# Sharing the weight-rounding pass of the quantised expert layers between the scalar and vector engines

A Trainium2 kernel in raw Bass, reviewed for correctness before it was run.

## The reference

~~~python
import numpy as np
import jax
import jax.numpy as jnp
def _softmax(x, axis=-1):
    return jax.nn.softmax(x, axis=axis)
def _gelu(x):
    return jax.nn.gelu(x, approximate=True)
def _silu(x):
    return jax.nn.silu(x)
def _sigmoid(x):
    return jax.nn.sigmoid(x)
def _layernorm(x, axis=-1, eps=1e-05):
    m = jnp.mean(x, axis=axis, keepdims=True)
    v = jnp.var(x, axis=axis, keepdims=True)
    return (x - m) / jnp.sqrt(v + eps)
def _scatter_add(tgt, idx, src, axis=0):
    return tgt.at[idx].add(src)
def _segment_sum(src, seg, n):
    return jax.ops.segment_sum(src, seg, n)
kernel_name = 'mk_decoder_postln_d1_seqx_r8_a633b9'
def setup_inputs(seed: int=0):
    np.random.seed(seed)
    _w = jnp.asarray
    def _rec_inputs():
        import jax
        import jax.numpy as jnp
        _rk = jax.random.key(seed)
        x = -0.000125 + 0.9999 * jax.random.normal(jax.random.fold_in(_rk, 1), (4, 256, 256), jnp.float32)
        _lenS = 256 - jax.random.randint(jax.random.fold_in(_rk, 7), (4,), 0, max(1, 256 // 4) + 1, jnp.int32)
        _lenS2 = 256 - jax.random.randint(jax.random.fold_in(_rk, 8), (4,), 0, max(1, 256 // 4) + 1, jnp.int32)
        fside_BxS2xS2_0 = -3.05549e-07 + 0.0199987 * jax.random.normal(jax.random.fold_in(_rk, 11), (4, 256, 256), jnp.float32)
        _ctx_1024P = jax.random.normal(jax.random.fold_in(_rk, 12), (4, 16, 128), jnp.float32)
        _ctx_1024c = jax.random.dirichlet(jax.random.fold_in(_rk, 512), 0.3 * jnp.ones((16,), jnp.float32), (4, 256))
        _ctx_1024t = jnp.einsum('bsk,bkd->bsd', _ctx_1024c, _ctx_1024P)
        _ctx_1024t = _ctx_1024t * jax.lax.rsqrt(jnp.mean(jnp.square(_ctx_1024t)) + 1e-12) * 0.953939
        ctx_1024 = 6.82029e-06 + 0.0200006 * (_ctx_1024t + 0.3 * jax.random.normal(jax.random.fold_in(_rk, 612), (4, 256, 128), jnp.float32))
        return (x, fside_BxS2xS2_0, ctx_1024)
    x, fside_BxS2xS2_0, ctx_1024 = _rec_inputs()
    def _L0_attn_setup():
        import jax, jax.numpy as jnp
        import numpy as np
        BLOCK = 32
        NUM_HEADS = 16
        HEAD_DIM = 128
        FP4_GRID = jnp.array([0.0, 0.5, 1.0, 1.5, 2.0, 3.0, 4.0, 6.0], dtype=jnp.float32)
        def quantize_to_mxfp4(w, block_size=BLOCK):
            D, F = w.shape
            blocks = w.reshape(D // block_size, block_size, F)
            amax = jnp.max(jnp.abs(blocks), axis=1)
            e = jnp.floor(jnp.log2(jnp.maximum(amax, 1e-12) / 6.0))
            scale = jnp.exp2(e)
            v = blocks / scale[:, None, :]
            idx = jnp.argmin(jnp.abs(jnp.abs(v)[..., None] - FP4_GRID), axis=-1)
            codes = jnp.sign(v) * FP4_GRID[idx]
            return (codes.reshape(D, F).astype(jnp.float32), scale.astype(jnp.float32))
        def _mxfp4_matmul(x, codes, scales, block_size=BLOCK):
            w = codes * jnp.repeat(scales, block_size, axis=0)
            return x @ w
        key = jax.random.key(seed)
        ks = jax.random.split(key, 9)
        B, S, D = (2, 256, 256)
        feat = NUM_HEADS * HEAD_DIM
        x = jax.random.normal(ks[0], (B, S, D), dtype=jnp.float32)
        def make_w(k, din, dout):
            w = jax.random.normal(k, (din, dout), dtype=jnp.float32) * (1.0 / np.sqrt(din))
            return quantize_to_mxfp4(w, BLOCK)
        wq_codes, wq_scales = make_w(ks[1], D, feat)
        wk_codes, wk_scales = make_w(ks[2], D, feat)
        wv_codes, wv_scales = make_w(ks[3], D, feat)
        wo_codes, wo_scales = make_w(ks[4], feat, D)
        bq = jnp.zeros((feat,), jnp.float32)
        bk = jnp.zeros((feat,), jnp.float32)
        bv = jnp.zeros((feat,), jnp.float32)
        bo = jnp.zeros((D,), jnp.float32)
        return {'x': x, 'wq_codes': wq_codes, 'wq_scales': wq_scales, 'bq': bq, 'wk_codes': wk_codes, 'wk_scales': wk_scales, 'bk': bk, 'wv_codes': wv_codes, 'wv_scales': wv_scales, 'bv': bv, 'wo_codes': wo_codes, 'wo_scales': wo_scales, 'bo': bo}
    _L0_attn_all = _L0_attn_setup()
    _L0_attn_in = {k: v for k, v in _L0_attn_all.items() if k in ('wq_codes', 'wq_scales', 'bq', 'wk_codes', 'wk_scales', 'bk', 'wv_codes', 'wv_scales', 'bv', 'wo_codes', 'wo_scales', 'bo')}
    del _L0_attn_all
    def _L0_xattn_setup():
        import jax, jax.numpy as jnp
        import numpy as np
        EPS = 1e-06
        QMAX = 127.0
        def _smooth_quant_linear(x, w):
            amax_x = jnp.max(jnp.abs(x), axis=0)
            amax_w = jnp.max(jnp.abs(w), axis=0)
            s = jnp.sqrt(jnp.maximum(amax_x, EPS) / jnp.maximum(amax_w, EPS))
            s = jnp.maximum(s, EPS)
            xs = x / s
            ws = w * s
            x_scale = jnp.maximum(jnp.max(jnp.abs(xs), axis=-1, keepdims=True), EPS) / QMAX
            w_scale = jnp.maximum(jnp.max(jnp.abs(ws), axis=-1, keepdims=True), EPS) / QMAX
            x_q = jnp.clip(jnp.round(xs / x_scale), -QMAX, QMAX)
            w_q = jnp.clip(jnp.round(ws / w_scale), -QMAX, QMAX)
            return x_q @ w_q.T * x_scale * w_scale.T
        def _expert_forward(xe, guw, dw):
            h = _smooth_quant_linear(xe, guw)
            gate, up = jnp.split(h, 2, axis=-1)
            a = jax.nn.silu(gate) * up
            return _smooth_quant_linear(a, dw)
        key = jax.random.key(seed)
        k1, k2, k3 = jax.random.split(key, 3)
        E, T, D, I = (8, 256, 256, 128)
        x = jax.random.normal(k1, (E, T, D), dtype=jnp.float32)
        gate_up_weight = jax.random.normal(k2, (E, 2 * I, D), dtype=jnp.float32) * 0.02
        down_weight = jax.random.normal(k3, (E, D, I), dtype=jnp.float32) * 0.02
        return {'x': x, 'gate_up_weight': gate_up_weight, 'down_weight': down_weight}
    _L0_xattn_all = _L0_xattn_setup()
    _L0_xattn_in = {k: v for k, v in _L0_xattn_all.items() if k in ()}
    del _L0_xattn_all
    def _L0_ffn_setup():
        import jax, jax.numpy as jnp
        import numpy as np
        TOP_K = 2
        key = jax.random.key(seed)
        ks = jax.random.split(key, 7)
        B, S, H = (2, 256, 256)
        E, A, NS = (8, 64, 2048)
        x = jax.random.normal(ks[0], (B, S, H), jnp.float32)
        gate_w = jax.random.normal(ks[1], (E, H), jnp.float32) * 0.01
        W = jax.random.normal(ks[2], (H, H), jnp.float32) * 0.02
        atoms = jax.random.normal(ks[3], (A, NS), jnp.float32) * 0.02
        expert_atom_weights = jax.random.normal(ks[4], (E, A), jnp.float32) * 0.1
        importance = jax.random.normal(ks[5], (E, NS), jnp.float32) * 0.1
        mask_idx = jax.random.randint(ks[6], (NS,), 0, H * H, jnp.int32)
        return dict(x=x, gate_w=gate_w, W=W, atoms=atoms, expert_atom_weights=expert_atom_weights, importance=importance, mask_idx=mask_idx)
    _L0_ffn_all = _L0_ffn_setup()
    _L0_ffn_in = {k: v for k, v in _L0_ffn_all.items() if k in ('gate_w', 'W', 'atoms', 'expert_atom_weights', 'importance', 'mask_idx')}
    del _L0_ffn_all
    return {'x': x, 'fside_BxS2xS2_0': fside_BxS2xS2_0, 'ctx_1024': ctx_1024, 'L0_attn_wq_codes': _L0_attn_in['wq_codes'], 'L0_attn_wq_scales': _L0_attn_in['wq_scales'], 'L0_attn_bq': _L0_attn_in['bq'], 'L0_attn_wk_codes': _L0_attn_in['wk_codes'], 'L0_attn_wk_scales': _L0_attn_in['wk_scales'], 'L0_attn_bk': _L0_attn_in['bk'], 'L0_attn_wv_codes': _L0_attn_in['wv_codes'], 'L0_attn_wv_scales': _L0_attn_in['wv_scales'], 'L0_attn_bv': _L0_attn_in['bv'], 'L0_attn_wo_codes': _L0_attn_in['wo_codes'], 'L0_attn_wo_scales': _L0_attn_in['wo_scales'], 'L0_attn_bo': _L0_attn_in['bo'], 'L0_ffn_gate_w': _L0_ffn_in['gate_w'], 'L0_ffn_W': _L0_ffn_in['W'], 'L0_ffn_atoms': _L0_ffn_in['atoms'], 'L0_ffn_expert_atom_weights': _L0_ffn_in['expert_atom_weights'], 'L0_ffn_importance': _L0_ffn_in['importance'], 'L0_ffn_mask_idx': _L0_ffn_in['mask_idx']}
def reference(x, fside_BxS2xS2_0, ctx_1024, L0_attn_wq_codes, L0_attn_wq_scales, L0_attn_bq, L0_attn_wk_codes, L0_attn_wk_scales, L0_attn_bk, L0_attn_wv_codes, L0_attn_wv_scales, L0_attn_bv, L0_attn_wo_codes, L0_attn_wo_scales, L0_attn_bo, L0_ffn_gate_w, L0_ffn_W, L0_ffn_atoms, L0_ffn_expert_atom_weights, L0_ffn_importance, L0_ffn_mask_idx):
    import jax
    import jax.numpy as jnp
    def _L0_attn_ref(x, wq_codes, wq_scales, bq, wk_codes, wk_scales, bk, wv_codes, wv_scales, bv, wo_codes, wo_scales, bo):
        import jax, jax.numpy as jnp
        import numpy as np
        BLOCK = 32
        NUM_HEADS = 16
        HEAD_DIM = 128
        FP4_GRID = jnp.array([0.0, 0.5, 1.0, 1.5, 2.0, 3.0, 4.0, 6.0], dtype=jnp.float32)
        def quantize_to_mxfp4(w, block_size=BLOCK):
            D, F = w.shape
            blocks = w.reshape(D // block_size, block_size, F)
            amax = jnp.max(jnp.abs(blocks), axis=1)
            e = jnp.floor(jnp.log2(jnp.maximum(amax, 1e-12) / 6.0))
            scale = jnp.exp2(e)
            v = blocks / scale[:, None, :]
            idx = jnp.argmin(jnp.abs(jnp.abs(v)[..., None] - FP4_GRID), axis=-1)
            codes = jnp.sign(v) * FP4_GRID[idx]
            return (codes.reshape(D, F).astype(jnp.float32), scale.astype(jnp.float32))
        def _mxfp4_matmul(x, codes, scales, block_size=BLOCK):
            w = codes * jnp.repeat(scales, block_size, axis=0)
            return x @ w
        B, S, D = x.shape
        q = _mxfp4_matmul(x, wq_codes, wq_scales) + bq
        k = _mxfp4_matmul(x, wk_codes, wk_scales) + bk
        v = _mxfp4_matmul(x, wv_codes, wv_scales) + bv
        q = q.reshape(B, S, NUM_HEADS, HEAD_DIM)
        k = k.reshape(B, S, NUM_HEADS, HEAD_DIM)
        v = v.reshape(B, S, NUM_HEADS, HEAD_DIM)
        scores = jnp.einsum('bqhd,bkhd->bhqk', q, k) / jnp.sqrt(jnp.float32(HEAD_DIM))
        attn = jax.nn.softmax(scores, axis=-1)
        out = jnp.einsum('bhqk,bkhd->bqhd', attn, v).reshape(B, S, NUM_HEADS * HEAD_DIM)
        return _mxfp4_matmul(out, wo_codes, wo_scales) + bo
    def _L0_xattn_ref(x, gate_up_weight, down_weight):
        import jax, jax.numpy as jnp
        import numpy as np
        EPS = 1e-06
        QMAX = 127.0
        def _smooth_quant_linear(x, w):
            amax_x = jnp.max(jnp.abs(x), axis=0)
            amax_w = jnp.max(jnp.abs(w), axis=0)
            s = jnp.sqrt(jnp.maximum(amax_x, EPS) / jnp.maximum(amax_w, EPS))
            s = jnp.maximum(s, EPS)
            xs = x / s
            ws = w * s
            x_scale = jnp.maximum(jnp.max(jnp.abs(xs), axis=-1, keepdims=True), EPS) / QMAX
            w_scale = jnp.maximum(jnp.max(jnp.abs(ws), axis=-1, keepdims=True), EPS) / QMAX
            x_q = jnp.clip(jnp.round(xs / x_scale), -QMAX, QMAX)
            w_q = jnp.clip(jnp.round(ws / w_scale), -QMAX, QMAX)
            return x_q @ w_q.T * x_scale * w_scale.T
        def _expert_forward(xe, guw, dw):
            h = _smooth_quant_linear(xe, guw)
            gate, up = jnp.split(h, 2, axis=-1)
            a = jax.nn.silu(gate) * up
            return _smooth_quant_linear(a, dw)
        return jax.vmap(_expert_forward)(x, gate_up_weight, down_weight)
    def _L0_ffn_ref(x, gate_w, W, atoms, expert_atom_weights, importance, mask_idx):
        import jax, jax.numpy as jnp
        import numpy as np
        TOP_K = 2
        B, S, H = x.shape
        xt = x.reshape(-1, H)
        logits = jnp.clip(xt @ gate_w.T, -50.0, 50.0)
        top_w, top_idx = jax.lax.top_k(logits, TOP_K)
        rw = jax.nn.softmax(top_w, axis=-1)
        deltas = jax.nn.softmax(expert_atom_weights, axis=-1) @ atoms
        weighted = deltas * jax.nn.sigmoid(importance)
        rows = mask_idx // H
        cols = mask_idx % H
        vals = jnp.einsum('tk,tks->ts', rw, weighted[top_idx])
        xg = xt[:, cols]
        contrib = jax.ops.segment_sum((xg * vals).T, rows, num_segments=H)
        out = xt @ W.T + contrib.T
        return out.reshape(B, S, H)
    x = _layernorm(x + _L0_attn_ref(x, L0_attn_wq_codes, L0_attn_wq_scales, L0_attn_bq, L0_attn_wk_codes, L0_attn_wk_scales, L0_attn_bk, L0_attn_wv_codes, L0_attn_wv_scales, L0_attn_bv, L0_attn_wo_codes, L0_attn_wo_scales, L0_attn_bo), axis=-1)
    x = _layernorm(x + _L0_xattn_ref(x, fside_BxS2xS2_0, ctx_1024), axis=-1)
    x = _layernorm(x + _L0_ffn_ref(x, L0_ffn_gate_w, L0_ffn_W, L0_ffn_atoms, L0_ffn_expert_atom_weights, L0_ffn_importance, L0_ffn_mask_idx), axis=-1)
    return x
_drawn_inputs = setup_inputs
def setup_inputs(seed=0):
    import zlib
    import numpy as np
    out = dict(_drawn_inputs(seed))
    spreads = {'L0_attn_bq': (0.0, 0.8),
     'L0_attn_bk': (0.0, 2.0),
     'L0_attn_bv': (0.0, 0.1),
     'L0_attn_bo': (0.0, 0.1)}
    factors = {'fside_BxS2xS2_0': 5.531,
     'ctx_1024': 5.352,
     'L0_attn_wq_scales': 3.311,
     'L0_attn_wk_scales': 3.317,
     'L0_attn_wv_scales': 2.973,
     'L0_ffn_gate_w': 22.375,
     'L0_ffn_atoms': 8.0,
     'L0_ffn_expert_atom_weights': 8.0,
     'L0_ffn_importance': 44.034}
    for name, (base, spread) in spreads.items():
        noise = np.random.default_rng([zlib.crc32(name.encode()), seed]).standard_normal(out[name].shape)
        drawn = base * np.exp(spread * noise) if base else spread * noise
        out[name] = jnp.asarray(drawn.astype(out[name].dtype))
    for name, factor in factors.items():
        out[name] = (out[name] * factor).astype(out[name].dtype)
    return out
~~~

## The kernel before

This version passed the check below.

Parts that the change does not touch are left out, as marked.

~~~python
from contextlib import ExitStack
import concourse.bass as bass
from concourse import mybir
F32 = mybir.dt.float32
F32R = mybir.dt.float32r
ALU = mybir.AluOpType
ACT = mybir.ActivationFunctionType
AX = mybir.AxisListType
P = 128
B, S, D = 4, 256, 256
HEADS, HD, BLK = 16, 128, 32
T = B * S
TILES = T // P
KT = D // P
PAIRS = HEADS // 2
STEPS = 2 * B
SCALE = float(HD) ** -0.5
I32, U32, BF16 = mybir.dt.int32, mybir.dt.uint32, mybir.dt.bfloat16
EXPERTS, ATOMS, NS = 8, 64, 2048
NS_TILES = NS // P
TABLE_ROWS = D * D + P
SETUP_DONE = 3
QK_SLOT = [0, 2, 3, 4, 5, 6, 8, 10]
V_SLOT = {0: 1, 5: 7, 6: 9, 7: 11}
UNITS = 12
# ... lines 26 to 36 left out
def attention(nc, x, w, bias_rows, moe, kept):
    with ExitStack() as ctx:
        def sb(name, shape, dt=F32):
            return ctx.enter_context(nc.sbuf_tensor(name, shape, dt))
        def ps(name, shape, dt=F32):
            return ctx.enter_context(nc.psum_tensor(name, shape, dt))
        def sem(name):
            return ctx.enter_context(nc.semaphore(name))
# ... lines 45 to 136 left out
        LOADS = [10, 5, 10, 5]
        def weight_parts(g, i):
# ... lines 139 to 142 left out
            return (z[g // 2][:, :, :, :].rearrange("p a b c -> p (a b c)") for z in (wqk_hi, wqk_lo))
        def within(i, t, ahead, count=STEPS * PAIRS):
            return not isinstance(i, int) or 0 <= STEPS * i + t + ahead < count
        def value_unit(i, t):
# ... lines 147 to 151 left out
        def _(sp):
            sp.dma_start(xrow, x.rearrange("b (s p) d -> p (b s) d", p=P)).then_inc(x_loaded, 16)
            def load(p, blocks=range(4)):
                for g in blocks:
                    if not isinstance(p, int) or p > 0:
                        sp.wait_ge(w_lo[g], p)
                    if g == 3:
                        codes, scales = w[6], w[7]
                        src = codes[bass.ds(p * 256, 256), :].rearrange("(k p) f -> p k f", p=P)
                        sp.dma_start(code[g][:, :].rearrange("p (k f) -> p k f", k=2), src).then_inc(w_loaded[g], 16)
                        rows = scales[bass.ds(p * 8, 8), :].rearrange("(k b) f -> b k f", k=2)
                        for b in range(4):
# ... lines 164 to 189 left out
        def _(pool):
# ... lines 191 to 195 left out
            for dst, src in ((idx_16, idx.rearrange("(t s) -> t s", s=P)), (mix, expert_atoms)):
                pool.dma_start(dst, src).then_inc(small_loaded, 16)
            for dst, src in ((idx_row, idx.rearrange("(a n) -> a n", a=1).broadcast_to([P, NS])),
                             (atoms_sb, atoms)):
                pool.dma_start(dst, src).then_inc(setup_loaded, 16)
            pool.memset(before, 1.0).then_inc(masks_ready, 1)
            pool.iota(spare_i, pattern=[[0, 1]], base=D * D, channel_multiplier=1).then_inc(masks_ready, 1)
# ... lines 203 to 205 left out
            def scatter(i, half):
# ... lines 207 to 215 left out
                pool.indirect_dma_start(
                    out=table, out_offset=bass.IndirectOffsetOnAxis(ap=tile_place[:, 0:1], axis=0),
                    in_=tile_rows[:, :], in_offset=None, compute_op=ALU.add).then_inc(scattered, 16)
            def multiply(g, i):
                pool.wait_ge(w_loaded[g], 16 * LOADS[g] * (i + 2))
                pool.tensor_tensor(code[g][:, :], code[g][:, :], scal[g][:, :], ALU.mult).then_inc(w_made[g], 1)
            def make_low(g, i):
                hi, lo = weight_parts(g, i)
                hold(pool, w_hi[g], i + 2, pool_passed)
                pool.tensor_tensor(lo, code[g][:, :], hi.bitcast(F32), ALU.subtract).then_inc(w_lo[g], 1)
            def step(i, t):
# ... lines 227 to 241 left out
                if within(i, t, 1):
                    hold(pool, rinv_ready, n + 2, pool_passed)
                    k = (t + 1) % 2
                    for q in range(2):
                        pool.tensor_scalar(prob[k][:, q, :], prob[k][:, q, :], rinv[k][:, q:q + 1], 1.0,
                                           ALU.mult, ALU.mult).then_inc(prob_ready, 1)
            def setup(t):
                if t == 4:
# ... lines 250 to 423 left out
        def _(dve):
# ... lines 425 to 432 left out
            def then(ins):
                count[0] += 1
                ins.then_inc(setup_step, 1)
                dve.wait_ge(setup_step, count[0])
            dve.wait_ge(small_loaded, 32)
            dve.tensor_copy(idx_16f, idx_16).then_inc(idx_float, 1)
# ... lines 439 to 449 left out
            then(dve.reciprocal(mix_s[:, 2:3], mix_s[:, 1:2]))
            dve.tensor_scalar(mix, mix, mix_s[:, 2:3], None, ALU.mult).then_inc(mix_ready, 1)
            def duplicates_first():
                then(dve.tensor_tensor(earlier, same, before.unsqueeze(1).broadcast_to([P, NS_TILES, P]), ALU.mult))
# ... lines 454 to 459 left out
            def setup(t):
# ... lines 461 to 470 left out
                elif t == 5:
                    dve.wait_ge(setup_pe, 4)
                    dve.tensor_tensor(scaled, op[0][:, 0:NS_TILES * EXPERTS], gates, ALU.mult)\
                       .then_inc(setup_dve, 1)
                elif t == 7:
                    dve.wait_ge(setup_pe, 5)
                    dve.tensor_copy(summed[:, :], op[1][:, 0:NS_TILES * EXPERTS]).then_inc(setup_dve, 1)
            def store_o(i, t, m, c):
# ... lines 479 to 481 left out
                dve.tensor_scalar(ot[:, bass.ds(head * T + b * S, S)], op[c % 2][:, 0:S],
                                  bias[:, bass.ds(2 * HEADS + head, 1)], None, ALU.add).then_inc(o_stored, 1)
            def step(i, t):
                n = STEPS * i + t
                if within(i, t, 2):
# ... lines 487 to 489 left out
                    dve.wait_ge(rowmax_ready, n + 3)
                    dve.tensor_scalar(negmax[k][:, :], rowmax[k][:, :], -SCALE, None, ALU.mult)\
                       .then_inc(negmax_ready, 1)
                if within(i, t, 5):
# ... lines 494 to 499 left out
                    dve.scalar_tensor_tensor(qk_lo[par][:, m, cols], proj[QK_SLOT[t] % 2][:, :],
                                             bias[:, bass.ds(m * HEADS + head, 1)],
                                             qk_hi[par][:, m, cols].bitcast(F32),
                                             ALU.add, ALU.subtract).then_inc(proj_lo, 1)
                if within(i, t, 1):
                    k = (t + 1) % 2
                    dve.wait_ge(exp_done, n + 2)
                    dve.reciprocal(rinv[k][:, :], rowsum[k][:, :]).then_inc(rinv_ready, 1)
                if within(i, t, 0):
                    dve.wait_ge(pt_hi_ready, n + 1)
# ... lines 510 to 526 left out
EPS_LN, EPS_Q, QMAX = 1e-5, 1e-6, 127.0
ROUND = 1.5 * 2.0 ** 23
INNER = 128
TB = S // P
NB = 2
NT = NB * TB
GROUPS = B // NB
HG, RING = 4, 4
UPB = TB * HEADS // HG
WIDE = EXPERTS * D
CHUNKS = WIDE // 512
CLIP = 50.0
LINKS = [("prep", None, "dve", (2, 3), ()),
# ... lines 540 to 551 left out
         ("x2", "dve", "act", (2, 3), ("q2", "row2")),
         ("gate", "act", "dve", (0, 1, 2, 3), ("mm2", "x2"))]
def count_links():
    counted, feeds, reads = {}, {"dve": 0, "act": 0}, {"dve": 0, "act": 0}
# ... lines 556 to 565 left out
def layers(nc, x, bo, guw, dw, gate_w, w_ffn, table, out, kept):
    ident, ot, wo_hi, wo_lo = kept
    links = count_links()
    with ExitStack() as ctx:
        def sb(name, shape, dt=F32):
            return ctx.enter_context(nc.sbuf_tensor(name, shape, dt))
        def sem(name):
            return ctx.enter_context(nc.semaphore(name))
# ... lines 574 to 586 left out
        raw = [region(WIDE) for k in range(KT)]
        def per_group(name, count, width, dt=F32):
            size = count * width * (2 if dt is BF16 else 4) // 4
            late = [region(size) for g in range(1, GROUPS)]
            late = [(a.bitcast(dt) if dt is not F32 else a).rearrange("p (n d) -> p n d", n=count) for a in late]
            return [sb(name, [P, count, width], dt)[:, :, :]] + late
        def small(name, width, dt=F32):
            return [sb(f"{name}{g}", [P, width], dt)[:, :] for g in range(GROUPS)]
# ... lines 595 to 604 left out
        row = per_group("row", NB, D)
        hidden = per_group("hidden", NT, 2 * INNER)
        gate, act_sb = per_group("gate", NT, INNER), per_group("act_sb", NT, INNER)
        x2t_hi, x2t_lo = ([z[:, g * NB * KT:(g + 1) * NB * KT, :] for g in range(GROUPS)] for z in (wo_hi, wo_lo))
        result = xb
        w_rows, g_rows = hidden[0], row[0][0:EXPERTS, 0, :]
        amax_w, amax_d, amax_x = small("amax_w", NB * KT), small("amax_d", NB), small("amax_x", NB * KT)
        inv_amax_w, inv_amax_d = small("inv_amax_w", NB * KT), small("inv_amax_d", NB)
        smooth, unsmooth = small("smooth", NB * KT), small("unsmooth", NB * KT)
        x_scale, w_scale = small("x_scale", NT), small("w_scale", NT)
        inv = [[sb(f"inv{g}_{k}", [P, NT])[:, :] for k in range(2)] for g in range(GROUPS)]
        round_bias = sb("round_bias", [P, 1])
        st = [sb(f"st{g}", [P, NT, 6]) for g in range(GROUPS)]
# ... lines 618 to 625 left out
        banks = [ctx.enter_context(nc.psum_tensor(f"banks{g}", [P, 4, 512], F32)) for g in range(GROUPS)]
# ... lines 627 to 639 left out
        pow_in, pow_out = sem("pow_in"), sem("pow_out")
        round_in, round_out = sem("round_in"), sem("round_out")
        x2t_hi_ready, x2t_ready = sem("x2t_hi_ready"), sem("x2t_ready")
        f_ready = [sem(f"f_ready{g}") for g in range(GROUPS)]
# ... lines 644 to 648 left out
        stored = [sem(f"stored{g}") for g in range(GROUPS)]
        chain = sem("chain")
        def low_by_dve(u):
            return u < NB * UPB and u % 2 == 0
        def low_count(u):
            return sum(low_by_dve(v) == low_by_dve(u) for v in range(u + 1))
        def low_part(eng, u, ready):
            heads, rows = unit_of(u)
            eng.wait_ge(o_hi_ready, u + 1)
            eng.tensor_tensor(o_lo[u % RING][:, :, :], ot_view[:, heads, rows],
                              o_hi[u % RING][:, :, :].bitcast(F32), ALU.subtract).then_inc(ready, 1)
        ot_view = ot[:, :].rearrange("p (h t) -> p h t", h=HEADS)
        def banks_of(g, name):
            b = links[name]["banks"]
            return banks[g][:, b[0]:b[-1] + 1, :].rearrange("p k n -> p (k n)")
        BY_ACT = [CHUNKS] * (GROUPS - 1) + [CHUNKS // 2]
        def weighted_by(g, f):
            n, c = f // CHUNKS, f % CHUNKS
            return ("act", BY_ACT[g] * n + c + 1) if c < BY_ACT[g] else \
                ("dve", (CHUNKS - BY_ACT[g]) * n + c - BY_ACT[g] + 1)
        def part_of(g, n):
            return raw[n % 2] if g < GROUPS - 1 else parts[n % 2]
        def flat(a):
            return a.rearrange("p n d -> p (n d)")
        CONSTS = 6
        GIVEN = [NB * UPB + n for n in (5, 8, 12, 12)]
        block = ctx.enter_context(nc.Block())
        @block.sync
        def _(sp):
            def load(g):
                bs = slice(NB * g, NB * (g + 1))
                sp.dma_start(gu_sb[g], guw[bs].rearrange("b (j p) d -> p (b j) d", p=P)).then_inc(q_in[g], 16)
                sp.dma_start(dw_sb[g], dw[bs].rearrange("b (j p) d -> p (b j) d", p=P)).then_inc(q_in[g], 16)
                sp.dma_start(xb[g], x[bs].rearrange("b (j p) d -> p (b j) d", p=P)).then_inc(x_in[g], 16)
            sp.dma_start(w_rows[:, 0:TB, :], w_ffn.rearrange("(j p) d -> p j d", p=P)).then_inc(w_in, 16)
            sp.dma_start(g_rows, gate_w).then_inc(w_in, 16)
            load(0)
            sp.dma_start(bo_row[:, :], bo.rearrange("(a n) -> a n", a=1).broadcast_to([P, D])).then_inc(bo_in, 16)
            for g in range(1, GROUPS):
                load(g)
            rows = table[0:D * D, :].rearrange("(k p r) e -> k p (r e)", k=KT, p=P)
            sp.wait_ge(o_used, B * UPB)
            for k in range(KT):
                sp.dma_start(raw[k], rows[k]).then_inc(raw_in[k], 16)
            for g in range(GROUPS):
                for n in range(NT):
# ... lines 695 to 700 left out
        def _(pool):
            pool.memset(ones[:, :], 1.0).then_inc(consts, 1)
            pool.memset(round_bias[:, :], ROUND).then_inc(consts, 1)
            pool.memset(half_power[:, 0:4], -0.5).then_inc(consts, 1)
            pool.memset(half_power[:, 4:8], 0.5).then_inc(consts, 1)
# ... lines 706 to 710 left out
            def power(g, width, sign):
# ... lines 712 to 714 left out
                pool.tensor_tensor(root[g][:, 0:width], base[g][:, 0:width], e, ALU.pow).then_inc(pow_out, 1)
            def low_parts(first, last):
                for u in range(first, last):
                    if not low_by_dve(u):
                        low_part(pool, u, o_lo_pool)
            def add_bias(g):
                pool.wait_ge(x_in[g], 16)
                pool.tensor_tensor(xb[g], xb[g], bo_row[:, :].unsqueeze(1).broadcast_to([P, NT, D]), ALU.add)\
                    .then_inc(xb_ready, 1)
            def experts_low(k):
# ... lines 725 to 730 left out
            def sum_parts(g, n):
                part, width = part_of(g, n), 2 * BY_ACT[g] * D
                pool.wait_ge(scaled_ready[g], BY_ACT[g] * (n + 1))
                while width > 2 * D:
                    width //= 2
                    folds[0] += 1
                    pool.tensor_tensor(part[:, 0:width], part[:, 0:width], part[:, width:2 * width], ALU.add)\
                        .then_inc(fold, 1)
                    pool.wait_ge(fold, folds[0])
                last = pool.tensor_tensor(part[:, 0:D], part[:, 0:D], part[:, D:2 * D], ALU.add)
                if g < GROUPS - 1:
                    folds[0] += 1
                    last.then_inc(fold, 1)
                    pool.wait_ge(fold, folds[0])
                    last = pool.tensor_tensor(x2[g][:, n, :], x2[g][:, n, :], part[:, 0:D], ALU.add)
                last.then_inc(sums_ready[g], 1)
            low_parts(0, UPB)
# ... lines 748 to 772 left out
        def _(pe):
# ... lines 774 to 777 left out
            def link(g, name):
# ... lines 779 to 783 left out
                return banks_of(g, name)
            def turn_rows(bank, src, width=D, eye=ident):
                for b in range(NB):
                    for k in range(width // P):
                        for j in range(TB):
                            at = (b * (width // P) + k) * S + j * P
                            last = pe.transpose(bank[:, at:at + P], src[:, b * TB + j, k * P:(k + 1) * P],
                                                eye[:, :])
                return last
            def spread(bank, diag, cols):
                for n, c in enumerate(cols):
                    last = pe.matmul(bank[:, n * P:(n + 1) * P], ones[:, :], diag[:, c, :], start=True, stop=True)
                return last
            def project(first, last_unit):
                for u in range(first, last_unit):
                    heads, rows = unit_of(u)
                    pe.wait_ge(o_lo_dve if low_by_dve(u) else o_lo_pool, low_count(u))
# ... lines 801 to 847 left out
            def route(g):
                link(g, "gate")
                for n in range(NT):
                    b, rows = n // TB, slice(n % TB * P, (n % TB + 1) * P)
# ... lines 852 to 856 left out
            def experts(g, n):
                for c in range(CHUNKS):
                    f = n * CHUNKS + c
                    b, rows = n // TB, slice(n % TB * P, (n % TB + 1) * P)
                    if f == 0:
                        pe.wait_ge(link_read[g]["dve"], links["gate"]["read"])
                        pe.wait_ge(wall_ready, KT)
                    if f >= CHUNKS:
                        engine, count = weighted_by(g, f - CHUNKS)
                        pe.wait_ge(f_used[g][engine], count)
                    cols = slice(c * 512, (c + 1) * 512)
                    for k in range(KT):
# ... lines 869 to 916 left out
            spread_row(1, "row2")
            second_layer(1)
            experts(0, 2)
            experts(0, 3)
            turn_x2(1)
            route(1)
            for n in range(NT):
                experts(1, n)
        @block.scalar
        def _(act):
            def high_parts(first, last):
                for u in range(first, last):
                    heads, rows = unit_of(u)
                    if u >= RING:
                        act.wait_ge(o_used, u - RING + 1)
                    act.copy(o_hi[u % RING][:, :, :], ot_view[:, heads, rows]).then_inc(o_hi_ready, 1)
            def arrived(g, name):
                act.wait_ge(link_ready[g], links[name]["number"] + 1)
                return banks_of(g, name)
            def row_of(g, name):
                act.copy(flat(row[g]), arrived(g, name)[:, 0:NB * D]).then_inc(link_read[g]["act"], 1)
            def rounded(g, src):
                rounds[0] += 1
                act.wait_ge(round_in, rounds[0])
                k = rounds[0] % 2
                for n in range(NT):
                    last = act.activation(src[:, n, :], src[:, n, :], ACT.Identity, scale=inv[g][k][:, n:n + 1],
                                          bias=round_bias[:, 0:1])
                last.then_inc(round_out, 1)
            rounds = [0]
            exps = [0]
            def exponential(dst, src, scale=1.0):
                exps[0] += 1
                act.wait_ge(exp_in, exps[0])
                act.activation(dst, src, ACT.Exp, scale=scale).then_inc(exp_out, 1)
            def hidden_exp(g):
                exponential(gate[g], hidden[g][:, :, 0:INNER], -1.0)
            def split_x2(g):
                bank = arrived(g, "x2")
                act.copy(flat(x2t_hi[g]), bank).then_inc(x2t_hi_ready, 1)
                act.wait_ge(x2t_ready, g + 1)
                act.sem_inc(link_read[g]["act"], 1)
                act.sem_inc(link_fed[g]["act"], 1)
            def weight_chunks(g, n):
                if n == 0:
                    act.wait_ge(weights_ready, g + 1)
                if n >= 2:
# ... lines 964 to 969 left out
                    act.wait_ge(f_ready[g], f + 1)
                    for h in range(2):
                        e = 2 * c + h
                        last = act.activation(part_of(g, n)[:, e * D:(e + 1) * D],
                                              banks[g][:, c, h * D:(h + 1) * D], ACT.Copy,
                                              scale=weight[g][:, n, e:e + 1])
                    last.then_inc(f_used[g]["act"], 1)
                    act.wait_ge(f_used[g]["act"], weighted_by(g, f)[1])
                    act.sem_inc(scaled_ready[g], 1)
            def route_exp(g):
                exponential(gap[:, :], gap[:, :])
            def experts_high(k):
                act.wait_ge(raw_in[k], 16)
                act.copy(wall_hi[:, k, 0:WIDE].rearrange("p (e r) -> p e r", e=EXPERTS),
                         raw[k].rearrange("p (r e) -> p e r", e=EXPERTS)).then_inc(wall_hi_ready, 1)
            high_parts(0, 7)
            act.wait_ge(wt_ready, 1)
            for k in range(KT):
                act.copy(wall_hi[:, k, WIDE:], banks[1][:, 2 + k, 0:D + EXPERTS]).then_inc(wall_hi_ready, 1)
            high_parts(7, GIVEN[1] + RING)
            rounded(0, scaled[0])
            rounded(0, hidden[0])
            high_parts(GIVEN[1] + RING, B * UPB)
            row_of(0, "row1")
            hidden_exp(0)
            experts_high(0)
            rounded(0, act_sb[0])
            rounded(0, gate[0])
            rounded(1, scaled[1])
            rounded(1, hidden[1])
            row_of(0, "row2")
            experts_high(1)
            row_of(1, "row1")
            hidden_exp(1)
            split_x2(0)
            route_exp(0)
            weight_chunks(0, 0)
            rounded(1, act_sb[1])
            rounded(1, gate[1])
            weight_chunks(0, 1)
            row_of(1, "row2")
            weight_chunks(0, 2)
            weight_chunks(0, 3)
            split_x2(1)
            route_exp(1)
            for n in range(NT):
                weight_chunks(1, n)
        @block.vector
        def _(dve):
            count = [0]
            def then(ins):
                count[0] += 1
                ins.then_inc(chain, 1)
                dve.wait_ge(chain, count[0])
            exps, powers = [0], [0]
            def arrived(g, name):
                dve.wait_ge(link_ready[g], links[name]["number"] + 1)
                return banks_of(g, name)
            def was_read(g, name, ins):
                ins.then_inc(link_read[g]["dve"], 1)
# ... lines 1030 to 1036 left out
                ins.then_inc(exp_in, 1)
            def exp_made():
                dve.wait_ge(exp_out, exps[0])
            def ask_power(ins):
                powers[0] += 1
                ins.then_inc(pow_in, 1)
                return powers[0]
            def statistics(g, src, tiles=range(NT)):
                for n in tiles:
                    ins = dve.bn_stats(st[g][:, n, :], src[:, n, :])
                then(ins)
                for n in tiles:
                    ins = dve.bn_aggr(mv[g][:, n, :], st[g][:, n, :])
                then(ins)
                return ask_power(dve.tensor_scalar(base[g][:, 0:len(tiles)], mv[g][:, tiles[0]:tiles[-1] + 1, 1],
                                                   EPS_LN, None, ALU.add))
            def normalise(g, src, dst, answer, tiles=range(NT)):
                dve.wait_ge(pow_out, answer)
                for k, n in enumerate(tiles):
                    yield dve.tensor_scalar(dst[:, n, :], src[:, n, :], mv[g][:, n, 0:1], root[g][:, k:k + 1],
                                            ALU.subtract, ALU.mult)
            def row_scales(g, src, scales):
                rounds[0] += 1
                then(dve.tensor_reduce(scales, src, AX.X, ALU.max, apply_absolute_value=True))
                then(dve.tensor_scalar(scales, scales, EPS_Q, 1.0 / QMAX, ALU.max, ALU.mult))
                dve.reciprocal(inv[g][rounds[0] % 2], scales).then_inc(round_in, 1)
                return rounds[0]
            def integers(dst, src, count):
                dve.wait_ge(round_out, count)
                return dve.tensor_scalar(dst, src, ROUND, QMAX, ALU.subtract, ALU.min)
            def turned(g, name, dst):
                src = arrived(g, name).bitcast(BF16)
                was_read(g, name, dve.tensor_scalar(flat(dst), src, -QMAX, None, ALU.max))
            rounds = [0]
            def ask_balance(g, inv_amax_weight, n):
                return ask_power(dve.scalar_tensor_tensor(base[g][:, 0:n], amax_x[g][:, 0:n], EPS_Q, inv_amax_weight,
                                                          ALU.max, ALU.mult))
            def balance(g, answer, n):
                s, u = smooth[g][:, 0:n], unsmooth[g][:, 0:n]
                dve.wait_ge(pow_out, answer)
                then(dve.tensor_scalar(s, root[g][:, 0:n], EPS_Q, None, ALU.max))
                then(dve.reciprocal(u, s))
                return s, u
            def diagonal(g, at, values, n):
                return dve.tensor_tensor(diag[g][:, at:at + n, :],
                                         ident[:, :].unsqueeze(1).broadcast_to([P, n, P]),
                                         values.unsqueeze(2).broadcast_to([P, n, P]), ALU.mult)
            def largest(dst, src, n):
                return dve.tensor_reduce(dst, src.rearrange("p (n t) -> p n t", n=n), AX.X, ALU.max,
                                         apply_absolute_value=True)
            def prepare(g):
                was_read(g, "prep", largest(amax_w[g], arrived(g, "prep"), NB * KT))
                then(dve.tensor_scalar(amax_w[g], amax_w[g], EPS_Q, None, ALU.max))
                then(dve.reciprocal(inv_amax_w[g], amax_w[g]))
            def prepare_second(g):
                was_read(g, "prepd", largest(amax_d[g], arrived(g, "prepd")[:, 0:NB * S], NB))
                then(dve.tensor_scalar(amax_d[g], amax_d[g], EPS_Q, None, ALU.max))
                then(dve.reciprocal(inv_amax_d[g], amax_d[g]))
            def wide(a, n):
                return a.rearrange("p (b n) -> p b n", b=NB).unsqueeze(2).broadcast_to([P, NB, TB, n])
            def tiles(a):
                return a.rearrange("p (b j) d -> p b j d", b=NB)
            def start(g):
                dve.wait_ge(xb_ready, g + 1)
                dve.wait_ge(o_used, NB * UPB * (g + 1))
                y = banks[g][:, 0:NB, :].rearrange("p b (j d) -> p (b j) d", j=TB)
                then(dve.tensor_tensor(y1[g], y, xb[g], ALU.add))
                return statistics(g, y1[g])
            def normalise_first(g, answer):
                for n, ins in enumerate(normalise(g, y1[g], x1[g], answer)):
                    if n == NT - 1:
                        feed(g, ins)
                fed_now(g, "x1")
            def ask_balance_first(g):
                was_read(g, "x1", largest(amax_x[g], arrived(g, "x1"), NB * KT))
                return ask_balance(g, inv_amax_w[g], NB * KT)
            def balance_first(g, answer):
                s, u = balance(g, answer, NB * KT)
                diagonal(g, 0, u, NB * KT)
                feed(g, diagonal(g, NB * KT, s, NB * KT))
            def quantise_first(g):
                bank = arrived(g, "scale")
                then(dve.tensor_tensor(tiles(scaled[g]), tiles(x1[g]), wide(bank[:, 0:NB * D], D), ALU.mult))
                x_round = row_scales(g, scaled[g], x_scale[g])
                was_read(g, "scale", dve.tensor_tensor(tiles(hidden[g]), tiles(gu_sb[g]),
                                                       wide(bank[:, NB * D:2 * NB * D], D), ALU.mult))
                w_round = row_scales(g, hidden[g], w_scale[g])
                feed(g, integers(q_rows[g][:, 0:NT, :], scaled[g], x_round))
                feed(g, integers(q_rows[g][:, NT:2 * NT, :], hidden[g], w_round))
                feed(g, diagonal(g, 0, w_scale[g], NT))
            def operands_first(g):
                turned(g, "xq", q_t[g][:, 0:NB * KT, :])
                turned(g, "wq", q_t[g][:, NB * KT:2 * NB * KT, :])
                dve.sem_inc(link_fed[g]["dve"], 1)
            def dequantise(g, name, row_name, dst):
                bank = arrived(g, name)
                dve.wait_ge(link_read[g]["act"], links[row_name]["read"])
                for n in range(NT):
                    ins = dve.scalar_tensor_tensor(dst[:, n, :], bank[:, n * D:(n + 1) * D],
                                                   x_scale[g][:, n:n + 1], row[g][:, n // TB, :], ALU.mult, ALU.mult)
                was_read(g, name, ins)
            def first_layer(g):
                dequantise(g, "mm1", "row1", hidden[g])
                dve.sem_inc(exp_in, 1)
                exps[0] += 1
                then(dve.tensor_tensor(act_sb[g], hidden[g][:, :, 0:INNER], hidden[g][:, :, INNER:], ALU.mult))
            def activate(g):
                exp_made()
                then(dve.tensor_scalar(gate[g], gate[g], 1.0, None, ALU.add))
                then(dve.reciprocal(gate[g], gate[g]))
                feed(g, dve.tensor_tensor(act_sb[g], act_sb[g], gate[g], ALU.mult))
                fed_now(g, "act")
            def ask_balance_second(g):
                was_read(g, "act", largest(amax_x[g][:, 0:NB], arrived(g, "act")[:, 0:NB * S], NB))
                return ask_balance(g, inv_amax_d[g], NB)
            def balance_second(g, answer):
                s, u = balance(g, answer, NB)
                diagonal(g, NT, u, NB)
                feed(g, diagonal(g, NT + NB, s, NB))
            def quantise_second(g):
                bank = arrived(g, "scale2")
                then(dve.tensor_tensor(tiles(act_sb[g]), tiles(act_sb[g]), wide(bank[:, 0:NB * P], P), ALU.mult))
                x_round = row_scales(g, act_sb[g], x_scale[g])
                was_read(g, "scale2", dve.tensor_tensor(tiles(gate[g]), tiles(dw_sb[g]),
                                                        wide(bank[:, NB * P:2 * NB * P], P), ALU.mult))
                w_round = row_scales(g, gate[g], w_scale[g])
                integers(q_rows[g][:, 0:NT, 0:INNER], act_sb[g], x_round)
                feed(g, integers(q_rows[g][:, NT:2 * NT, 0:INNER], gate[g], w_round))
                feed(g, diagonal(g, 0, w_scale[g], NT))
            def operands_second(g):
                turned(g, "q2", q_t[g][:, 0:2 * NB, :])
                dve.sem_inc(link_fed[g]["dve"], 1)
            def second_layer(g):
                dequantise(g, "mm2", "row2", y1[g])
                then(dve.tensor_tensor(y1[g], y1[g], x1[g], ALU.add))
                return statistics(g, y1[g])
            def normalise_second(g, answer):
                for n, ins in enumerate(normalise(g, y1[g], x2[g], answer)):
                    if n == NT - 1:
                        feed(g, ins)
                fed_now(g, "x2")
            def split_x2(g):
                bank = arrived(g, "x2")
                dve.wait_ge(x2t_hi_ready, g + 1)
                dve.tensor_tensor(flat(x2t_lo[g]), bank, flat(x2t_hi[g]).bitcast(F32),
                                  ALU.subtract).then_inc(x2t_ready, 1)
            def read_logits(g):
                arrived(g, "gate")
                then(dve.tensor_scalar(logit[:, :, :], banks[g][:, :, D:D + EXPERTS], CLIP, -CLIP, ALU.min, ALU.max))
                was_read(g, "gate", dve.tensor_tensor(x2[g], banks[g][:, :, 0:D], x2[g], ALU.add))
            def route(g):
                for n in range(NT):
# ... lines 1189 to 1195 left out
                exp_made()
                then(dve.tensor_scalar(share[:, :, 0], gap[:, :], 1.0, None, ALU.add))
                then(dve.reciprocal(share[:, :, 0], share[:, :, 0]))
                then(dve.tensor_tensor(share[:, :, 1], gap[:, :], share[:, :, 0], ALU.mult))
                for k, dst in enumerate((weight[g], second)):
                    every = iota8[:, :].unsqueeze(1).broadcast_to([P, NT, EXPERTS])
                    then(dve.tensor_tensor(dst[:, :, :], every,
                                           top_f[:, :, k:k + 1].broadcast_to([P, NT, EXPERTS]), ALU.is_equal))
                    then(dve.tensor_tensor(dst[:, :, :], dst[:, :, :],
                                           share[:, :, k:k + 1].broadcast_to([P, NT, EXPERTS]), ALU.mult))
                dve.tensor_tensor(weight[g][:, :, :], weight[g][:, :, :], second[:, :, :], ALU.add)\
                   .then_inc(weights_ready, 1)
                dve.wait_ge(weights_ready, g + 1)
            def mix(g, n):
                dst = x2[g][:, n, :]
                for c in range(BY_ACT[g], CHUNKS):
                    f = n * CHUNKS + c
                    dve.wait_ge(f_ready[g], f + 1)
                    for h in range(2):
                        e = 2 * c + h
                        ins = dve.scalar_tensor_tensor(dst, banks[g][:, c, h * D:(h + 1) * D],
                                                       weight[g][:, n, e:e + 1], dst, ALU.mult, ALU.add)
                        if h == 0:
                            then(ins)
                    ins.then_inc(f_used[g]["dve"], 1)
                    dve.wait_ge(f_used[g]["dve"], weighted_by(g, f)[1])
                dve.wait_ge(sums_ready[g], n + 1)
                dve.tensor_tensor(dst, part_of(g, n)[:, 0:D], dst, ALU.add).then_inc(sums_used, 1)
                dve.wait_ge(sums_used, n + 1)
            def finish(g, tiles=range(NT)):
                for ins in normalise(g, x2[g], result[g], statistics(g, x2[g], tiles), tiles):
                    ins.then_inc(result_ready, 1)
            def low_parts(first, last):
                for u in range(first, last):
                    if low_by_dve(u):
                        low_part(dve, u, o_lo_dve)
# ... lines 1232 to 1278 left out
def program(nc, inputs, out):
    a = inputs
    table = nc.dram_tensor("table", (TABLE_ROWS, EXPERTS), F32, kind="Internal").ap()
    with ExitStack() as ctx:
        def sb(name, shape, dt=F32):
            return ctx.enter_context(nc.sbuf_tensor(name, shape, dt))
        kept = (sb("ident", [P, P]), sb("ot", [P, HEADS * T]), sb("wo_hi", [P, HEADS, D], F32R),
                sb("wo_lo", [P, HEADS, D], F32R))
        w = [a[f"L0_attn_w{m}_{part}"] for m in "qkvo" for part in ("codes", "scales")]
        attention(nc, a["x"], w, [a[f"L0_attn_b{m}"] for m in "qkv"],
                  [a["L0_ffn_mask_idx"], a["L0_ffn_importance"], a["L0_ffn_atoms"],
# ... lines 1290 to 1292 left out
_INS = ["x", "fside_BxS2xS2_0", "ctx_1024",
# ... lines 1294 to 1297 left out
def kernel(**inputs):
# ... lines 1299 to 1303 left out
    for name in _INS:
        a = np.ascontiguousarray(inputs[name])
        arrays["in_" + name] = a
        args[name] = nc.dram_tensor("in_" + name, a.shape, mybir.dt.from_np(a.dtype), kind="ExternalInput").ap()
    out = nc.dram_tensor("out_0", (B, S, D), F32, kind="ExternalOutput").ap()
# ... lines 1309 to 1312 left out
~~~

## The change

The int8-style quantisation rounds scaled rows by computing `x * inv + ROUND`, and until now the scalar engine did this for every row tile. The change moves the first `OWN` row tile of each weight operand (`hidden[g]` in the first layer, `gate[g]` in the second) to the vector engine, which would otherwise wait for the scalar engine's answer. Activations keep the old path. The vector engine rounds its tile straight after it publishes the inverse scales, then joins both halves before it turns the rows into integers.

~~~diff
--- before.py
+++ after.py
@@ -669,8 +669,9 @@
         def part_of(g, n):
             return raw[n % 2] if g < GROUPS - 1 else parts[n % 2]
         def flat(a):
             return a.rearrange("p n d -> p (n d)")
+        OWN = 1
         CONSTS = 6
         GIVEN = [NB * UPB + n for n in (5, 8, 12, 12)]
         block = ctx.enter_context(nc.Block())
         @block.sync
@@ -934,13 +935,13 @@
                 act.wait_ge(link_ready[g], links[name]["number"] + 1)
                 return banks_of(g, name)
             def row_of(g, name):
                 act.copy(flat(row[g]), arrived(g, name)[:, 0:NB * D]).then_inc(link_read[g]["act"], 1)
-            def rounded(g, src):
+            def rounded(g, src, first=0):
                 rounds[0] += 1
                 act.wait_ge(round_in, rounds[0])
                 k = rounds[0] % 2
-                for n in range(NT):
+                for n in range(first, NT):
                     last = act.activation(src[:, n, :], src[:, n, :], ACT.Identity, scale=inv[g][k][:, n:n + 1],
                                           bias=round_bias[:, 0:1])
                 last.then_inc(round_out, 1)
             rounds = [0]
@@ -987,26 +988,26 @@
             for k in range(KT):
                 act.copy(wall_hi[:, k, WIDE:], banks[1][:, 2 + k, 0:D + EXPERTS]).then_inc(wall_hi_ready, 1)
             high_parts(7, GIVEN[1] + RING)
             rounded(0, scaled[0])
-            rounded(0, hidden[0])
+            rounded(0, hidden[0], OWN)
             high_parts(GIVEN[1] + RING, B * UPB)
             row_of(0, "row1")
             hidden_exp(0)
             experts_high(0)
             rounded(0, act_sb[0])
-            rounded(0, gate[0])
+            rounded(0, gate[0], OWN)
             rounded(1, scaled[1])
-            rounded(1, hidden[1])
+            rounded(1, hidden[1], OWN)
             row_of(0, "row2")
             experts_high(1)
             row_of(1, "row1")
             hidden_exp(1)
             split_x2(0)
             route_exp(0)
             weight_chunks(0, 0)
             rounded(1, act_sb[1])
-            rounded(1, gate[1])
+            rounded(1, gate[1], OWN)
             weight_chunks(0, 1)
             row_of(1, "row2")
             weight_chunks(0, 2)
             weight_chunks(0, 3)
@@ -1054,13 +1055,21 @@
                 dve.wait_ge(pow_out, answer)
                 for k, n in enumerate(tiles):
                     yield dve.tensor_scalar(dst[:, n, :], src[:, n, :], mv[g][:, n, 0:1], root[g][:, k:k + 1],
                                             ALU.subtract, ALU.mult)
-            def row_scales(g, src, scales):
+            def row_scales(g, src, scales, own=0):
                 rounds[0] += 1
                 then(dve.tensor_reduce(scales, src, AX.X, ALU.max, apply_absolute_value=True))
                 then(dve.tensor_scalar(scales, scales, EPS_Q, 1.0 / QMAX, ALU.max, ALU.mult))
-                dve.reciprocal(inv[g][rounds[0] % 2], scales).then_inc(round_in, 1)
+                inverse = inv[g][rounds[0] % 2]
+                dve.reciprocal(inverse, scales).then_inc(round_in, 1)
+                if own:
+                    dve.wait_ge(round_in, rounds[0])
+                    for n in range(own):
+                        ins = dve.tensor_scalar(src[:, n, :], src[:, n, :], inverse[:, n:n + 1], ROUND,
+                                                ALU.mult, ALU.add)
+                    count[0] += 1
+                    ins.then_inc(chain, 1)
                 return rounds[0]
             def integers(dst, src, count):
                 dve.wait_ge(round_out, count)
                 return dve.tensor_scalar(dst, src, ROUND, QMAX, ALU.subtract, ALU.min)
@@ -1119,10 +1128,11 @@
                 then(dve.tensor_tensor(tiles(scaled[g]), tiles(x1[g]), wide(bank[:, 0:NB * D], D), ALU.mult))
                 x_round = row_scales(g, scaled[g], x_scale[g])
                 was_read(g, "scale", dve.tensor_tensor(tiles(hidden[g]), tiles(gu_sb[g]),
                                                        wide(bank[:, NB * D:2 * NB * D], D), ALU.mult))
-                w_round = row_scales(g, hidden[g], w_scale[g])
+                w_round = row_scales(g, hidden[g], w_scale[g], OWN)
                 feed(g, integers(q_rows[g][:, 0:NT, :], scaled[g], x_round))
+                dve.wait_ge(chain, count[0])
                 feed(g, integers(q_rows[g][:, NT:2 * NT, :], hidden[g], w_round))
                 feed(g, diagonal(g, 0, w_scale[g], NT))
             def operands_first(g):
                 turned(g, "xq", q_t[g][:, 0:NB * KT, :])
@@ -1158,10 +1168,11 @@
                 then(dve.tensor_tensor(tiles(act_sb[g]), tiles(act_sb[g]), wide(bank[:, 0:NB * P], P), ALU.mult))
                 x_round = row_scales(g, act_sb[g], x_scale[g])
                 was_read(g, "scale2", dve.tensor_tensor(tiles(gate[g]), tiles(dw_sb[g]),
                                                         wide(bank[:, NB * P:2 * NB * P], P), ALU.mult))
-                w_round = row_scales(g, gate[g], w_scale[g])
+                w_round = row_scales(g, gate[g], w_scale[g], OWN)
                 integers(q_rows[g][:, 0:NT, 0:INNER], act_sb[g], x_round)
+                dve.wait_ge(chain, count[0])
                 feed(g, integers(q_rows[g][:, NT:2 * NT, 0:INNER], gate[g], w_round))
                 feed(g, diagonal(g, 0, w_scale[g], NT))
             def operands_second(g):
                 turned(g, "q2", q_t[g][:, 0:2 * NB, :])
~~~

## The check

The check is the build for the chip, then a run in the instruction-level simulator with its race detector on. The run must end, and the outputs must be finite and agree with the reference within bounds. The ways it can end:

A. it passes
B. a data race: two accesses to the same memory (SBUF, PSUM or DRAM) that nothing orders, a PSUM bank conflict among them
C. a semaphore race: a wait that different increments can meet, or an increment or clear that is not ordered with a wait and can change what the wait sees
D. deadlock or hang: instructions wait on each other for ever, whether the build finds the cycle, the simulator stops, or the run times out
E. NaN or inf turns up in an output or on the way
F. wrong values: finite, but they differ from the reference by more than the check allows
G. a read of memory that was never written or still holds another tile's data, or an access out of bounds
H. the build refuses the kernel: no space, an operand or instruction that the hardware rules do not allow, or a check of the builder such as low-precision accumulation
I. the chip stops the program with an error

## The review, before the run

**Split of the tile.** `NT = NB * TB = 4` and `OWN = 1`. The scalar engine now runs `for n in range(first, NT)` over n = 1, 2, 3, so `last` is always bound and `round_out` still rises by one per call. The vector engine writes `src[:, 0, :]`. The byte ranges are disjoint, and together they cover the operand. The four weight calls on the scalar side pass `OWN`, and the four activation calls do not. On the vector side, only the two `w_scale` calls of `row_scales` pass it, each run for two groups. The two sides agree.

**Read of the inverse.** `dve.reciprocal(inverse, scales).then_inc(round_in, 1)` is followed by `dve.wait_ge(round_in, rounds[0])`. Only this reciprocal increments `round_in`, once per round, in order on one engine. Round 2 therefore waits for 2, which needs both reciprocals complete. The Trainium skill's VectorE page warns that a per-partition scalar from the previous op is read stale without a semaphore. This wait is that semaphore.

**In-place write of tile 0.** The earlier accesses are the scaling `tensor_tensor`, which is unchanged, and the `tensor_reduce` inside `then(...)`, which is waited for. The scalar engine's reads touch tiles 1 to 3 only.

**Read by `integers`.** The weight call needs both parts. `dve.wait_ge(round_out, count)` covers the scalar engine, and the new `dve.wait_ge(chain, count[0])` stands before the weight `integers` in both `quantise_first` and `quantise_second`. `count` inside `integers` is a parameter that shadows the list only there; the new waits use the closure's list.

**The `chain` count.** The own part does `count[0] += 1` and `ins.then_inc(chain, 1)` with the wait deferred. With `own = 1`, one instruction carries one increment. Between it and its wait lie only the activation `integers` and, in the first layer, its `feed`, which signals a link. No `then` intervenes, so only this increment can meet the wait. Over the kernel this adds four increments and four counts, so later `then` waits stay aligned.

**Reuse of `inv[g][k]`.** The buffer returns two rounds later. By then the vector engine has waited on `round_out` for the scalar engine's reads and on `chain` for its own read.

**Aliased regions.** `hidden[0]` also serves as `w_rows`, and the second group's buffers are carved from `region`. The new write falls between a vector write of the whole operand and a vector read of the whole operand, both of which existed before. Whatever ordered outside users against those two also orders them against the new write.

**Deadlock.** The vector engine raises `round_in` before it waits for it, and that wait depends on nothing else. The scalar engine's call order is unchanged, with rounds 1 to 8 in the same sequence. No cycle appears.

**Operands.** `tensor_scalar` with a `[P, 1]` fp32 pointer, an immediate, `ALU.mult` and `ALU.add` is an ordinary form. `prob` is scaled with a pointer and `1.0` in the attention half. All operands are fp32 in SBUF over 128 partitions. There is no PSUM access, so no bank conflict is added. The exact in-place overlap keeps each element at its own address.

**Numerics.** `ROUND` is 1.5·2^23, exact in fp32, and the scaled values are at most about 127, so the add rounds to an integer. The scalar engine uses one fused rounding, while the vector engine may round the product first. They differ only when the product lies within about 4e-6 of a half-integer. Tile 0 holds 2·(128·256 + 128·128) ≈ 98,000 weights over both groups, so perhaps one changes by one step. Rounding first also resembles the reference's `round(ws / w_scale)`. The remaining risk is a top-2 tie turned by such a step.

The place that deserves the least trust is the deferred `chain` increment, because it breaks the usual pairing of increment and wait in `then`. Both callers restore the pairing before the data is read.

A 92%, B 3%, C 1%, D 1%, E 0.5%, F 1.5%, G 0.5%, H 0.4%, I 0.1%.

Forecast: A.

## The result

The version passed the check.

## Which parts matter

Each of these was run through the same check:

- the change without its part at lines 1123 to 1164 (from `w_round = row_scales(g, hidden[g], w_scale[g])`) of the kernel before: gave wrong values ("output 0 (4, 256, 256): relative error 7.701e-01 (under 2e-2 is asked for); farthest at (2, 137, 81): 3.739989757537842 for -2.610569477081299")

## Why

**The handover of tile 0.** The scalar engine gives up n = 0 through `for n in range(first, NT)` with `first = OWN`. The vector engine must take it up through `row_scales(g, hidden[g], w_scale[g], OWN)` and its twin for `gate[g]`. The run with a part left out decides this place. With lines 1123 to 1164 as before, the scalar engine still skips tile 0, but `own` is 0 on the vector side. The output was then off by a relative 7.701e-01.

By the code, `integers` in that run computes `min(v - ROUND, QMAX)` on a value that never had `ROUND` added. That gives about -12,582,912, and `turned` clamps it with `-QMAX` to -127. Every quantised weight of tile 0 becomes -127. Everything stays finite, and every count still balances because `round_out` rises once per call either way, so the fault shows only as wrong values.

By the load layout `p (b j) d`, tile 0 is the first 128 weight rows of the first batch of each group. In the second layer these are output columns 0 to 127. The farthest point, (2, 137, 81), lies in batch 2 and column 81. That fits, though one point after a later layer that mixes columns is no proof.

**The inverse scale.** The vector engine reads `inverse[:, n:n + 1]` directly after its own reciprocal wrote it. `dve.wait_ge(round_in, rounds[0])` orders the two, and in the code shown only that reciprocal increments `round_in`. Without the wait, the multiply would have nothing between it and its scalar operand (not run).

**The join before the weight integers.** The operand now has two writers. `dve.wait_ge(round_out, count)` covers tiles 1 to 3, and `dve.wait_ge(chain, count[0])` covers tile 0. Dropping the second wait alone would leave tile 0's write and its read on one engine with no semaphore wait on that write in the code shown (not run). The run above removes the own write together with its wait, so it does not test the wait by itself.

**The deferred count.** `count[0] += 1` belongs to one instruction, the last of the loop over `own`. The code between the increment and its wait shows no `then`, so the wait names exactly this increment. Omitting `count[0] += 1` would let every later `then` pass at least one increment early, one more with each such round (not run). A larger `OWN` would still increment once, on the last instruction only, and its safety would rest on that instruction's completion standing for the others (not run).

**Reuse of `inv[g][k]`.** Writes of one buffer are two rounds apart. Before the second write, the vector engine has passed the `round_out` and `chain` waits that close both readers.

**Rounding.** The largest scaled value is about 127, so adding 1.5·2^23 rounds to an integer on either engine. Rounding the product before the add changes a result only extremely near a half-integer, and the output stayed within the 2e-2 bound.

The evidence does not settle whether each new wait is needed by itself, how many integers changed, or whether the change saves time.

## On a chip

The pass does not show that the vector and scalar engines round the two parts of one operand alike on a chip: the skill's ScalarE page gives that engine one fused rounding for scale and bias, while nothing shown fixes the vector engine's intermediate rounding. The stale pointer-scalar read that the VectorE page reports on trn2 is answered in the code by the `round_in` wait. No timing or chip run is shown.

## The review in hindsight

The forecast was right. The step that decided it was the first one: the scalar engine's four weight calls pass `OWN`, the vector engine's two `w_scale` calls pass it for both groups, and "together they cover the operand". The run with the caller lines left out confirms that this agreement carries the result.

The checks of `round_in`, `round_out` and `chain` also hold against the printed code. They are argued rather than tested, because no run removes a single wait.

The ranking was neither confirmed nor refuted. The review gave the least trust to the deferred `chain` increment, which no run tests by itself. The one break that was run came from the two-sided split, which loses correctness without upsetting any count. The review stated the agreement but did not work out what a mismatch would produce: an unrounded tile driven to -127 throughout.

## What to carry to other kernels

When part of a loop moves from one engine to another, list which indices each side now handles for every call, and check that the union is the whole operand. Semaphore counts can balance perfectly while a tile is skipped, as in the run above, where the result was finite and wrong. When one engine writes a per-partition scalar and then reads it in its next instruction, look for a semaphore wait between the two, since the skill's VectorE page reports stale reads without one.
